# A change to a kernel

A Trainium2 kernel in raw Bass. Each change is traced through the code before it is run; then its result is given, and at the end why.

## The inputs

From the reference program:

~~~python
kernel_name = 'mk_early_fusion_embed_d1_tok_img1024_r4_794f15'
~~~

The reference program's inputs, by name, type and shape:

~~~text
x: float32 [16, 3, 96, 96]
x_txt: int32 [16, 32]
L0_tok_W: float32 [256, 768]
L0_tok_b: float32 [256]
L0_txt_weight_l: float32 [32000, 128]
L0_txt_weight_r: float32 [128, 256]
L0_attn_W_q: float32 [256, 1024]
L0_attn_W_k: float32 [256, 1024]
L0_attn_W_v: float32 [256, 1024]
L0_attn_W_gate: float32 [256, 1024]
L0_attn_b_gate: float32 [1024]
L0_attn_W_o: float32 [1024, 256]
L0_ffn_Wg: float32 [256, 8]
L0_ffn_W1: float32 [8, 256, 512]
L0_ffn_b1: float32 [8, 512]
L0_ffn_W2: float32 [8, 512, 256]
L0_ffn_b2: float32 [8, 256]
~~~

## The kernel

This version passes the check below. Parts that the changes do not touch are left out, as marked.

~~~python
from contextlib import ExitStack
import numpy as np
import concourse.bass as bass
from concourse import mybir
F32 = mybir.dt.float32
F32R = mybir.dt.float32r
I32 = mybir.dt.int32
U32 = mybir.dt.uint32
ALU = mybir.AluOpType
ACT = mybir.ActivationFunctionType
AX_X = mybir.AxisListType.X
P = 128
B, NP, NT = 16, 36, 32
T = NP + NT
TOK = B * T
D, PD = 256, 768
KE = 128
VOCAB = 32000
H, DK = 16, 64
HP = H // 2
E, FH = 8, 512
DC, PC, FC = D // P, PD // P, FH // P
HALF = TOK // 2
GB = 4
G = B // GB
GT = GB * T
HB = B // 2
U_LIMIT = 1e25
LN_EPS = 1e-5
MATS = 3
GATE, KEY, QUERY = range(MATS)
WA = MATS * DC * P
WG = WA + 1 + DC * P
VW = 2 * P
WV = DC * VW
VT = -(-TOK // P)
VC = -(-VT // 2)
VTAIL = TOK - (VT - 1) * P
IT = HP // 2
def score_parts(g):
    end, at, parts = GT * (g + 1), 0, []
# ... lines 42 to 56 left out
BN = -(-TOK // P)
OPB = (0, 1, 2, 3, 5, 4)
OW = D + E
LG = slice(P, P + E)
# ... lines 61 to 65 left out
def build(nc, x_idx, patches, w_tok, b_tok, w_l, w_r, w_attn, w_v, w_o, w_ot, w_gate, w_1, w_2, b_1, b_2, out, xrows, yrows):
    with ExitStack() as ctx:
        def sem(name):
            return ctx.enter_context(nc.semaphore(name))
        cursor = [16512]
        def sb(name, shape, dt=F32, at=None):
            c = cursor if at is None else at
            t = nc.alloc_sbuf_tensor_at(name, shape, dt, offset=c[0])
            c[0] += -(-int(np.prod(shape[1:])) * 4 // 32) * 32
            assert c[0] <= nc.sbuf_usable_end
            return t
        hT = sb("hT", [P, DC, TOK])
        at_xn = cursor[0]
        xnhi = sb("xnhi", [P, DC, TOK], F32R)
        xnlo = sb("xnlo", [P, DC, TOK], F32R)
        start_o = cursor[0]
        oT = sb("oT", [P, HP, TOK])
        wo = sb("wo", [P, HP, OW])
        end_o = cursor[0]
        causal = sb("causal", [P, sum(PW)])
        first = sb("first", [P, HALF])
        ident = sb("ident", [P, P])
        mean_w = sb("mean_w", [P, P])
        ones = sb("ones", [P, 1])
        eps = sb("eps", [P, 1])
        warm = sb("warm", [P, 1])
# ... lines 92 to 97 stand in the diff
        own = sb("own", [P, DC, P + E])
        tri = sb("tri", [P, P], F32R)
        ones_m = sb("ones_m", [P, P], F32R)
        expert_no = sb("expert_no", [P, RT, PICKS, E])
        steps = sb("steps", [P, E, BN])
# ... lines 103 to 115 left out
        before = sb("before", [P, E])
# ... lines 117 to 123 left out
        gath = sb("gath", [P, G, KE])
        gT = sb("gT", [P, B * NT])
        wr = sb("wr", [P, D])
        cursor[0] = max(cursor[0], start_w + E * WF * 4)
        start = cursor[0]
        u_g = sb("u_g", [P, TOK])
        U = sb("U", [P, TOK])
        invU = sb("invU", [P, TOK])
# ... lines 132 to 138 stand in the diff
        pb_end = cursor[0]
        start_hi = (nc.sbuf_usable_end - E * WF * 4) // 32 * 32
        assert pb_end <= start_hi
        w1hi = nc.alloc_sbuf_tensor_at("w1hi", [P, E, WF], F32R, offset=start_hi)
        cursor[0] = start_hi
        wraw = [sb(f"wraw{i}", [P, WA + 1]) for i in range(2)]
        bneg = [sb(f"bneg{i}", [P, 1]) for i in range(2)]
        whi = [sb(f"whi{i}", [P, MATS, DC, P], F32R) for i in range(2)]
        wlo = [sb(f"wlo{i}", [P, MATS, DC, P], F32R) for i in range(2)]
        wv = sb("wv", [P, DC, VW])
        wvhi = sb("wvhi", [P, DC, VW], F32R)
        wvlo = sb("wvlo", [P, DC, VW], F32R)
# ... lines 151 to 190 left out
        xg = [sb(f"xg{i}", [P, D], at=over) for i in range(XG)]
        xthi = [sb(f"xthi{i}", [P, D], F32R, at=over) for i in range(2)]
        xtlo = [sb(f"xtlo{i}", [P, D], F32R, at=over) for i in range(2)]
        hb = [sb(f"hb{i}", [P, FH], at=over) for i in range(2)]
# ... lines 195 to 201 stand in the diff
        gk = [sb(f"gk{i}", [P, TOK], at=over) for i in range(2)]
        gv = [sb(f"gv{i}", [P, TOK], at=over) for i in range(2)]
        head_sum = sb("head_sum", [P, P], at=over)
        gw = sb("gw", [P, WG], at=over)
        gneg = sb("gneg", [P, 1], at=over)
        assert over[0] <= pb_end
        assert cursor[0] <= nc.sbuf_usable_end, cursor[0]
        ps = ctx.enter_context(nc.psum_tensor("ps", [P, 8, 512], F32))
        def slot(k, n=GT):
            return ps[:, 2 * k:2 * k + 2, 0:n]
        def half(t, c, lead=()):
            return t[(slice(None),) + lead + (slice(c * HALF, (c + 1) * HALF),)].rearrange(
# ... lines 214 to 226 stand in the diff
            return ps[:, OPB[r % len(OPB)], LG]
        def token0(r):
            return min(r * P, TOK - P)
        def last_group(r):
            return (token0(r) + P - 1) // GT
        s_idx_in, s_idx, s_gath = sem("s_idx_in"), sem("s_idx"), sem("s_gath")
        s_emb_in = [sem(f"s_emb_in{i}") for i in range(EP + 1)]
        s_wr, s_wo, s_wg = sem("s_wr"), sem("s_wo"), sem("s_wg")
# ... lines 235 to 242 stand in the diff
        s_uok, s_qraw, s_a, s_qa = sem("s_uok"), sem("s_qraw"), sem("s_a"), sem("s_qa")
        s_vmm, s_vev, s_pmm, s_p, s_omm, s_o = (sem(n) for n in ("s_vmm", "s_vev", "s_pmm", "s_p", "s_omm", "s_o"))
        s_wv, s_wvhi, s_wvlo = sem("s_wv"), sem("s_wvhi"), sem("s_wvlo")
        s_okcol, s_okmm, s_ok, s_way = sem("s_okcol"), sem("s_okmm"), sem("s_ok"), sem("s_way")
        s_op, s_mom, s_std2, s_shift, s_norm, s_hrow = (
            sem(n) for n in ("s_op", "s_mom", "s_std2", "s_shift", "s_norm", "s_hrow"))
        s_pick, s_prev, s_count, s_ranked = (sem(n) for n in ("s_pick", "s_prev", "s_count", "s_ranked"))
        s_wot, s_gmean, s_own, s_wogmm, s_wog = (sem(n) for n in ("s_wot", "s_gmean", "s_own", "s_wogmm", "s_wog"))
        s_xrows, s_out = sem("s_xrows"), sem("s_out")
        s_yin, s_comb = [sem(f"s_yin{i}") for i in range(len(COMB))], sem("s_comb")
        s_scat = [sem(f"s_scat{i}") for i in range(NY)]
        s_prob, s_exps, s_share, s_place, s_entry, s_tabmm, s_owner, s_tab = (
            sem(n) for n in ("s_prob", "s_exps", "s_share", "s_place", "s_entry", "s_tabmm", "s_owner", "s_tab"))
        s_w1, s_w2, s_bias, s_w1hi, s_w1lo, s_xthi = (
            sem(n) for n in ("s_w1", "s_w2", "s_bias", "s_w1hi", "s_w1lo", "s_xthi"))
        s_gx = [sem(f"s_gx{i}") for i in range(XG)]
        s_tx, s_xt, s_up, s_hb, s_th, s_hr, s_dn, s_yb = (
            sem(n) for n in ("s_tx", "s_xt", "s_up", "s_hb", "s_th", "s_hr", "s_dn", "s_yb"))
        s_gw, s_gset, s_gproj, s_gread, s_gterm, s_gbc, s_gdone = (
            sem(n) for n in ("s_gw", "s_gset", "s_gproj", "s_gread", "s_gterm", "s_gbc", "s_gdone"))
        s_link, s_link2, s_first, s_causal = sem("s_link"), sem("s_link2"), sem("s_first"), sem("s_causal")
        block = ctx.enter_context(nc.Block())
        def early(n, count):
            return isinstance(n, int) and n < count
# ... lines 267 to 277 left out
        def _(sp):
            sp.dma_start(idx_i[:], x_idx).then_inc(s_idx_in, 16)
            for i in range(EP):
                k = slice(i * PC // EP, (i + 1) * PC // EP)
                sp.dma_start(wtok[:, k], w_tok[:, k]).then_inc(s_emb_in[i], 16)
                sp.dma_start(pt[:, 0, k], patches[0, :, k]).then_inc(s_emb_in[i], 16)
                if i == 0:
                    sp.dma_start(wr[:], w_r).then_inc(s_wr, 16)
# ... lines 286 to 295 stand in the diff
                sp.dma_start(wo[:, :, o:o + P], w_o[:, :, m * P:(m + 1) * P]).then_inc(s_wo, 16)
            sp.dma_start(b1[:], b_1).then_inc(s_bias, 16)
            def load_value_weights(k):
                sp.wait_ge(s_wvlo, k)
                sp.dma_start(wv[:], w_v[k]).then_inc(s_wv, 16)
            load_value_weights(1)
            for hp in range(1, HP):
                if hp + 1 < HP:
                    sp.wait_ge(s_wlo, hp)
                    sp.dma_start(wraw[(hp + 1) % 2][:], w_attn[hp + 1, :, 0:WA + 1]).then_inc(s_wload[(hp + 1) % 2], 16)
                k = hp // 2 + 1
                if hp % 2 and k + 1 < IT:
                    load_value_weights(k + 1)
                for e in (hp - 1,) if hp < HP - 1 else (hp - 1, hp):
                    sp.dma_start(w1[:, e], w_1[:, e]).then_inc(s_w1, 16)
            sp.wait_ge(s_ok, 1)
            in_range = sp.value_load(ok_sum[0:1, 0:1], min_val=0, max_val=P)
            with sp.If(in_range < P):
                with sp.Fori(0, HP) as hp:
                    sp.wait_ge(s_gdone, hp + 1)
                    sp.dma_start(gw[:], w_attn[bass.ds(hp, 1)].rearrange("o p n -> (o p) n")
                                 ).then_inc(s_gw, 16)
            sp.wait_ge(s_way, 1)
            sp.wait_ge(s_o, 4 * HP)
            sp.dma_start(w2[:], w_2).then_inc(s_w2, 16)
            sp.dma_start(b2[:], b_2.to_broadcast([P, E * D])).then_inc(s_bias, 16)
            for r in range(RT):
                sp.wait_ge(s_norm, r + 1)
                p0 = DUP if r == RT - 1 else 0
                for i in range(PICKS):
                    at = i * TOK + token0(r)
                    sp.dma_start(xrows[at + p0:at + P], xrow[p0:P, r]).then_inc(s_xrows, 16)
            sp.wait_ge(s_xrows, 16 * PICKS * RT)
            for i in range(NY):
                sp.wait_ge(s_scat[i], 16 * len(range(i, NB, NY)))
# ... lines 331 to 336 left out
            for n, (r0, r1) in enumerate(COMB):
                sp.wait_ge(s_comb, n + 1)
# ... lines 339 to 341 left out
                else:
                    sp.dma_start(out[r0 * P:TOK], yin[DUP:P, 1, r0]).then_inc(s_out, 16)
            sp.wait_ge(s_out, 16 * len(COMB))
        def three(pe, outs, pairs):
            for n, dst in enumerate(outs):
                for i, (shi, slo, mhi, mlo) in enumerate(pairs):
                    pe.matmul(dst, slo, mhi[n], start=(i == 0), stop=False)
                    pe.matmul(dst, shi, mlo[n], start=False, stop=False)
                    last = pe.matmul(dst, shi, mhi[n], start=False, stop=(i == len(pairs) - 1))
# ... lines 351 to 358 stand in the diff
                        pe.wait_ge(s_emb_in[EP], 16)
# ... lines 360 to 429 stand in the diff
                    first_values(2 + mat)
            def first_values(j):
                if j >= 2:
                    pe.wait_ge(s_vev, j - 1)
                value_tiles(j, 4 + j % 2)
            def value_tiles(j, bank):
                for q in range(2 if j < VC - 1 else 1):
                    r = 2 * j + q
                    w = P if r < VT - 1 else VTAIL
                    tok = slice(r * P, r * P + w)
# ... lines 440 to 445 left out
            def values(k, j):
                pe.wait_ge(s_wvlo, k + 1)
                pe.wait_ge(s_vev, VC * k + j)
                value_tiles(j, 6)
            def pair_scores(a, par, g, bank=4):
                pe.wait_ge(s_qa, 2 * a + 1 + g // 2)
# ... lines 452 to 477 left out
            def pair_step(hp):
                par, chunks = hp % 2, value_chunks(hp)
                def chunk(at):
                    if at in chunks:
                        values(hp // 2 + 1, chunks[at])
                pe.wait_ge(s_wlo, hp + 1)
                if early(hp, 2):
                    pe.wait_ge(s_exp, 2)
                    pe.wait_ge(s_ku, 2)
                pe.wait_ge(s_qraw, 2 * hp - 1)
                project(hp, par, GATE, 0)
                pe.wait_ge(s_qraw, 2 * hp)
                project(hp, par, GATE, 1)
                if early(hp, 2):
                    pe.wait_ge(s_vev, VC)
                else:
                    mix(hp - 2, par, G - 1)
                pair_scores(hp - 1, 1 - par, 0)
                pe.wait_ge(s_exp, 2 * hp + 1)
                project(hp, par, KEY, 0)
                chunk(1)
                pe.wait_ge(s_exp, 2 * hp + 2)
                project(hp, par, KEY, 1)
                mix(hp - 1, 1 - par, 0)
                chunk(2)
                pair_scores(hp - 1, 1 - par, 1)
                pe.wait_ge(s_ku, 2 * hp + 1)
                project(hp, par, QUERY, 0)
                chunk(3)
                mix(hp - 1, 1 - par, 1)
                pair_scores(hp - 1, 1 - par, 2)
                chunk(4)
                pe.wait_ge(s_ku, 2 * hp + 2)
                project(hp, par, QUERY, 1)
# ... lines 512 to 530 stand in the diff
            pe.wait_ge(s_okcol, 1)
            pe.wait_ge(s_vev, VC * IT)
            pe.matmul(ps[0:1, 6, 0:1], ok_col[:, 0:1], ones[:, 0:1], start=True, stop=True).then_inc(s_okmm, 1)
            def out_part(r, a0, a1):
                tok, bank = slice(token0(r), token0(r) + P), OPB[r % len(OPB)]
                if a0 == 0 and r >= len(OPB):
# ... lines 537 to 543 left out
            pe.wait_ge(s_wo, 16 * DC)
            pe.wait_ge(s_qraw, 2 * HP)
# ... lines 546 to 583 left out
            with pe.If(in_range < P):
                for r in range(4):
                    tok = slice(token0(r), token0(r) + P)
# ... lines 587 to 658 left out
            def turn_h(b, par):
                pe.wait_ge(s_hb, b + 1)
                if not early(b, 2):
                    pe.wait_ge(s_hr, b - 1)
                for j in range(FC):
                    last = pe.transpose(ps[:, 3 + par, j * P:(j + 1) * P], hb[par][:, j * P:(j + 1) * P], ident[:])
                last.then_inc(s_th, 1)
# ... lines 666 to 711 left out
        def _(act):
            def embed_patches(c):
                act.wait_ge(s_patch_mm, c + 1)
                for m in range(DC):
                    last = act.activation(
                        hT[:, m, c * HALF:(c + 1) * HALF].rearrange("p (b t) -> p b t", t=T)[:, :, 0:NP],
# ... lines 718 to 732 stand in the diff
                act.wait_ge(s_wload[par], wload)
                if not early(hp, 2):
                    act.wait_ge(s_proj, 2 * MATS * (hp - 1))
                act.activation(whi[par][:].rearrange("p a b n -> p (a b n)"), wraw[par][:, 0:WA], ACT.Copy)
                act.activation(bneg[par][:], wraw[par][:, WA:WA + 1], ACT.Copy, scale=-1.0).then_inc(s_whi, 1)
            def split_values(k):
                act.wait_ge(s_wv, 16 * k + 16)
                if not early(k, 1):
                    act.wait_ge(s_vmm, VC * k)
                act.activation(wvhi[:], wv[:], ACT.Copy).then_inc(s_wvhi, 1)
            def evacuate_gate(hp, par, c):
                tok = slice(c * HALF, (c + 1) * HALF)
                act.wait_ge(s_whi, hp + 1)
                act.wait_ge(s_proj, proj_done(hp, GATE, c))
                if not early(hp, 1):
                    act.wait_ge(s_scan, 2 * hp - 1 + c)
                later = u_g[:, tok].rearrange("p (b t) -> p b t", t=T)[:, :, 1:T]
                act.activation(u_g[:, tok].rearrange("p (j b t) -> p j b t", j=2, t=T)[:, :, :, 1:T],
                               slot(proj_slot(hp, GATE, c)).rearrange("p j (b t) -> p j b t", t=T)[:, :, :, 1:T],
                               ACT.Exp, bias=bneg[par][:], scale=-1.0).then_inc(s_exp, 1)
                act.wait_ge(s_exp, 2 * hp + 1 + c)
                act.activation(later, later, ACT.Copy, bias=1.0).then_inc(s_u, 1)
# ... lines 755 to 759 left out
            def evacuate_values(k, j, bank=6):
                act.wait_ge(s_vmm, VC * k + j + 1)
                if j < VC - 1:
                    act.activation(vt[k % 2][:, 2 * j:2 * j + 2].rearrange("p q d -> p (q d)"), ps[:, bank, :], ACT.Copy
                                   ).then_inc(s_vev, 1)
                else:
                    act.activation(vt[k % 2][0:VTAIL, 2 * j], ps[0:VTAIL, bank, 0:VW], ACT.Copy).then_inc(s_vev, 1)
# ... lines 767 to 770 left out
            def pair_step(hp):
                par, chunks = hp % 2, value_chunks(hp)
                def chunk(at):
                    if at in chunks:
                        evacuate_values(hp // 2 + 1, chunks[at])
                evacuate_gate(hp, par, 0)
                evacuate_gate(hp, par, 1)
                if not early(hp, 2):
                    evacuate_o(hp - 2, G - 1)
                if hp + 1 < HP:
                    split_pair(hp + 1, 1 - par, 16 * ((hp + 1) // 2 + 1))
                chunk(1)
                evacuate_o(hp - 1, 0)
                chunk(2)
                evacuate_q(hp, 0)
                chunk(3)
                evacuate_o(hp - 1, 1)
                chunk(4)
                evacuate_q(hp, 1)
                evacuate_o(hp - 1, 2)
                chunk(5)
            def split_expert(e):
                act.activation(w1hi[:, e], w1[:, e], ACT.Copy).then_inc(s_w1hi, 1)
            act.wait_ge(s_const, 4)
# ... lines 795 to 814 stand in the diff
            evacuate_values(0, 3, 5)
            evacuate_q(0, 1)
            evacuate_values(0, 4, 4)
            for hp in range(1, HP):
                if hp == 1 or (hp % 2 == 0 and hp // 2 + 1 < IT):
                    split_values(hp // 2 + 1)
# ... lines 821 to 846 left out
            def relu(b, par):
# ... lines 848 to 852 left out
                for j in range(FC):
                    col = b1[:, bass.ds(e, 1), j:j + 1].rearrange("p o n -> p (o n)")
                    last = act.activation(hr[par][:, j * P:(j + 1) * P], ps[:, 3 + par, j * P:(j + 1) * P], ACT.Relu,
                                          bias=col)
# ... lines 857 to 861 left out
            def normalise_of(r):
                act.wait_ge(s_shift, r + 1)
                act.activation(xrow[:, r].rearrange("p (c n) -> p c n", n=P), summed(r), ACT.Identity, bias=shift[:, r:r + 1],
                               scale=rstd_r[:, r:r + 1]).then_inc(s_norm, 1)
# ... lines 866 to 888 left out
        def _(dve):
            links = [0]
            def link(ins):
                links[0] += 1
                ins.then_inc(s_link, 1)
                dve.wait_ge(s_link, links[0])
            dve.wait_ge(s_idx_in, 16)
            link(dve.tensor_copy(idx_f[:], idx_i[:]))
            link(dve.tensor_scalar(idx_n[:], idx_f[:], 0.0, float(VOCAB), ALU.is_lt, ALU.mult))
# ... lines 898 to 942 stand in the diff
                if not early(hp, 1):
                    dve.wait_ge(s_a, 4 * hp - 2 + 2 * c)
                dve.tensor_tensor_scan(U[:, c * HALF:(c + 1) * HALF], u_g[:, c * HALF:(c + 1) * HALF], first[:],
                                       1.0, ALU.mult, ALU.add).then_inc(s_scan, 1)
            def decay_keys(hp, par, c):
                dve.wait_ge(s_scan, 2 * hp + c + 1)
                dve.wait_ge(s_proj, proj_done(hp, KEY, c))
                if c == 0 and not early(hp, 2):
                    dve.wait_ge(s_pmm, 4 * hp - 4)
                dve.tensor_tensor(half(kU[par][:, 0:TOK], c), slot(proj_slot(hp, KEY, c)), half(U, c), ALU.mult).then_inc(s_ku, 1)
            def in_bounds(hp):
                dve.wait_ge(s_uok, hp + 1)
                dve.scalar_tensor_tensor(u_ok[:], U[:].rearrange("p (b t) -> p b t", t=T)[:, :, T - 1], U_LIMIT,
                                         u_ok[:], ALU.is_le, ALU.mult).then_inc(s_uok, 1)
            def invert(hp, g):
                if not early(hp, 1):
                    dve.wait_ge(s_qa, 2 * hp - 1 + g // 2)
                dve.reciprocal(invU[:, g * GT:(g + 1) * GT], U[:, g * GT:(g + 1) * GT]).then_inc(s_a, 1)
            def mask(a, g, bank=4):
                dve.wait_ge(s_pmm, 4 * a + g + 1)
# ... lines 963 to 967 left out
            def pair_step(hp, par):
                scan(hp, 0)
                mask(hp - 1, 0)
                scan(hp, 1)
                decay_keys(hp, par, 0)
                decay_keys(hp, par, 1)
                in_bounds(hp)
                invert(hp, 0)
                mask(hp - 1, 1)
                invert(hp, 1)
                mask(hp - 1, 2)
# ... lines 979 to 997 stand in the diff
            for c in range(2):
                scan(0, c)
                decay_keys(0, 0, c)
            in_bounds(0)
            for g in range(G):
# ... lines 1003 to 1012 left out
            def general():
                dve.wait_ge(s_o, 4 * HP)
                dve.wait_ge(s_qa, 2 * HP)
# ... lines 1016 to 1208 left out
        def _(pool):
# ... lines 1210 to 1214 left out
            pool.affine_select(out=ident[:], in_=ident[:], compare_op=ALU.not_equal, fill=1.0, base=0,
                               pattern=[[-1, P]], channel_multiplier=1).then_inc(s_const, 1)
            pool.wait_ge(s_idx, 1)
            for g in range(G):
                pool.indirect_dma_start(out=gath[:, g, :], out_offset=None, in_=w_l,
                                        in_offset=bass.IndirectOffsetOnAxis(ap=idx_u[:, g:g + 1], axis=0),
                                        bounds_check=VOCAB - 1).then_inc(s_gath, 16)
# ... lines 1222 to 1232 left out
            pool.wait_ge(s_causal, 1)
            for g in range(G):
                for r, t0, t1, at in PARTS[g][0:2]:
                    to = PAT[g] + at + t1 - t0
# ... lines 1237 to 1242 stand in the diff
            iota(expert_no[:], [[0, RT], [0, PICKS], [1, E]], 0)
            iota(steps[:], [[0, E], [P, BN]], 0)
            iota(block_start[:], [[P, NB]], 0)
            iota(block_no[:], [[1, NB], [0, E]], 0)
            iota(place[:], [[1, P]], 0)
            iota(row_no[:, 0:RT - 1], [[P, RT - 1], [TOK, PICKS]], 1, 1)
# ... lines 1249 to 1254 left out
            pool.wait_ge(s_link2, 2)
            pool.memset(steps[:, :, 0:1], -1.0)
            pool.memset(row_no[0:DUP, RT - 1], 0.0)
# ... lines 1258 to 1286 stand in the diff
            for hp in range(1, HP):
                if hp % 2 == 0 and hp // 2 + 1 < IT:
                    split_values(hp // 2 + 1)
                pair_step(hp, hp % 2, tail=hp == HP - 1)
            pool.wait_ge(s_w1, 16 * E)
            for e in range(E):
                pool.wait_ge(s_w1hi, e + 1)
                pool.tensor_tensor(w1lo[:, e], w1[:, e], w1hi[:, e].bitcast(F32), ALU.subtract).then_inc(s_w1lo, 1)
            def gather(b):
                if b >= XG:
                    pool.wait_ge(s_tx, b - XG + 1)
                pool.indirect_dma_start(out=xg[b % XG][:], out_offset=None, in_=xrows,
                                        in_offset=bass.IndirectOffsetOnAxis(ap=gather_u[:, b:b + 1], axis=0),
                                        bounds_check=PICKS * TOK - 1).then_inc(s_gx[b % XG], 16)
# ... lines 1301 to 1315 left out
def kernel(x, x_txt, L0_tok_W, L0_tok_b, L0_txt_weight_l, L0_txt_weight_r, L0_attn_W_q, L0_attn_W_k, L0_attn_W_v,
# ... lines 1317 to 1322 left out
    def rows(w, n):
        w = a(w)
        return w.reshape(n, P, w.shape[-1]).transpose(1, 0, 2)
# ... lines 1326 to 1328 left out
    arrays = {
        "x_idx": c(a(x_txt).reshape(G, P).T),
        "patches": c(runs.transpose(0, 3, 2, 1)),
        "w_tok": c(rows(a(L0_tok_W).T, PC)),
        "b_tok": c(a(L0_tok_b).reshape(DC, P).T),
        "w_l": c(a(L0_txt_weight_l)),
        "w_r": c(a(L0_txt_weight_r)),
# ... lines 1336 to 1342 stand in the diff
        "b_1": c(a(L0_ffn_b1).reshape(E, FC, P).transpose(2, 0, 1)),
        "b_2": a(L0_ffn_b2).reshape(1, E * D),
    }
    nc = bacc.Bacc("TRN2", target_bir_lowering=False, num_devices=1)
    ins = {n: nc.dram_tensor(n, v.shape, mybir.dt.from_np(v.dtype), kind="ExternalInput").ap()
# ... lines 1348 to 1354 left out
~~~

## The check

Each version is built for the chip and then run in the instruction-level simulator with its race detector on. The run must end, and the outputs must be finite and agree with the reference within bounds. A version can fail by a data race, a semaphore race, a deadlock, NaN or inf, wrong values, a read of memory that it has not written, or a refusal by the build. The simulator fills memory that was never written with NaN and refuses most reads of bytes that still belong to an earlier tile.

## Change 1, to the kernel above

~~~diff
--- before.py
+++ after.py
@@ -92,6 +92,10 @@
         btok = sb("btok", [P, DC])
         u_ok = sb("u_ok", [P, B])
         ok_col = sb("ok_col", [P, 1])
+        spread1 = [sb(f"spread1{i}", [P, 6]) for i in range(2)]
+        moments1 = sb("moments1", [P, VT, 2])
+        std1 = sb("std1", [P, VT])
+        rstd1 = sb("rstd1", [P, VT])
         ok_sum = sb("ok_sum", [1, 1], I32)
         b1 = sb("b1", [P, E, FC])
         wg = sb("wg", [P, DC, E])
@@ -132,7 +136,6 @@
         qraw = sb("qraw", [P, TOK])
         kU = [sb(f"kU{i}", [P, VT * P]) for i in range(2)]
         ln_end = cursor[0]
-        at_xc = cursor[0]
         qA = [sb(f"qA{i}", [P, TOK]) for i in range(2)]
         vt = [sb(f"vt{i}", [P, VT, VW]) for i in range(2)]
         pb = [sb(f"pb{i}", [P, 2, max(PW)]) for i in range(2)]
@@ -195,7 +198,6 @@
         hr = [sb(f"hr{i}", [P, FH], at=over) for i in range(2)]
         yb = [sb(f"yb{i}", [P, D], at=over) for i in range(NY)]
         assert over[0] <= end_o, (over[0], end_o)
-        xc = nc.alloc_sbuf_tensor_at("xc", [P, 2, DC, HALF], F32, offset=at_xc)
         over = [start]
         gx = sb("gx", [P, DC, TOK], at=over)
         gq, ga, gsum, gprod = (sb(n, [P, TOK], at=over) for n in ("gq", "ga", "gsum", "gprod"))
@@ -214,13 +216,17 @@
                 "p (j n) -> p j n", j=2)
         def banks(t):
             return t.rearrange("p (j n) -> p j n", j=2)
-        def squares(c):
-            return oT[:, DC * c:DC * (c + 1), 0:HALF]
-        def rstd(c):
-            return oT[:, 2 * DC + c, 0:HALF]
-        def deviation_at(c):
-            return oT[:, 2 * DC + 2 + c, 0:HALF]
-        wot = oT[:, 0:4, HALF:HALF + 512]
+        wot = oT[:, 0:DC, 0:HP * P]
+        def stream_tile(i):
+            return oT[:, DC + i, 0:D]
+        def tile_bank(r):
+            return r if r < 4 else 5 + (r - 4) % 3
+        def tile_tokens(r):
+            return P if r < VT - 1 else VTAIL
+        def turned(r):
+            return ps[:, tile_bank(r), D:2 * D].rearrange("p (m t) -> p m t", t=P)[:, :, 0:tile_tokens(r)]
+        def tile_of(t, r):
+            return t[:, :, r * P:r * P + tile_tokens(r)]
         def summed(r):
             return ps[:, OPB[r % len(OPB)], 0:2 * (P + E)].rearrange("p (c n) -> p c n", n=P + E)[:, :, 0:P]
         def gated(r):
@@ -235,8 +241,8 @@
         s_const = sem("s_const")
         s_gt_mm, s_gt = sem("s_gt_mm"), sem("s_gt")
         s_patch_mm, s_text_mm, s_emb, s_txt = sem("s_patch_mm"), sem("s_text_mm"), sem("s_emb"), sem("s_txt")
-        s_mean, s_xc, s_sq, s_var, s_std = sem("s_mean"), sem("s_xc"), sem("s_sq"), sem("s_var"), sem("s_std")
-        s_rstd, s_xn, s_xnhi, s_xnlo = sem("s_rstd"), sem("s_xn"), sem("s_xnhi"), sem("s_xnlo")
+        s_hturn, s_mom1, s_std, s_xn, s_xturn = (sem(n) for n in ("s_hturn", "s_mom1", "s_std", "s_xn", "s_xturn"))
+        s_xnhi, s_xnlo, s_whi0 = sem("s_xnhi"), sem("s_xnlo"), sem("s_whi0")
         s_wload = [sem("s_wload0"), sem("s_wload1")]
         s_whi, s_wlo = sem("s_whi"), sem("s_wlo")
         s_proj, s_exp, s_u, s_scan, s_ku = sem("s_proj"), sem("s_exp"), sem("s_u"), sem("s_scan"), sem("s_ku")
@@ -286,10 +292,9 @@
                     sp.dma_start(btok[:], b_tok).then_inc(s_wr, 16)
                     sp.dma_start(wg[:], w_gate).then_inc(s_wg, 16)
             sp.dma_start(pt[:, 1], patches[1]).then_inc(s_emb_in[EP], 16)
-            for hp in range(2):
-                sp.dma_start(wraw[hp][:], w_attn[hp, :, 0:WA + 1]).then_inc(s_wload[hp], 16)
-                if hp == 0:
-                    sp.dma_start(wv[:], w_v[0]).then_inc(s_wv, 16)
+            sp.dma_start(wraw[0][:], w_attn[0, :, 0:WA + 1]).then_inc(s_wload[0], 16)
+            sp.dma_start(wv[:], w_v[0]).then_inc(s_wv, 16)
+            sp.dma_start(wraw[1][:], w_attn[1, :, 0:WA + 1]).then_inc(s_wload[1], 16)
             sp.dma_start(wot, w_ot).then_inc(s_wot, 16)
             for m in range(DC):
                 o = m * (P + E)
@@ -351,8 +356,8 @@
             return last
         @block.tensor
         def _(pe):
-            def embed_patches(c):
-                for k in range(PC):
+            def embed_patches(c, steps):
+                for k in steps:
                     if c == 0 and k % (PC // EP) == 0:
                         pe.wait_ge(s_emb_in[k // (PC // EP)], 32)
                     if c == 1 and k == 0:
@@ -360,70 +365,88 @@
                     for m in range(DC):
                         last = pe.matmul(ps[:, 4 * c + m, 0:HB * NP], wtok[:, k, m * P:(m + 1) * P],
                                          pt[:, c, k, :], start=(k == 0), stop=(k == PC - 1))
-                last.then_inc(s_patch_mm, 1)
+                if k == PC - 1:
+                    last.then_inc(s_patch_mm, 1)
+            def turn_gathered():
+                pe.wait_ge(s_const, 5)
+                pe.wait_ge(s_gath, 16 * G)
+                for g in range(G):
+                    last = pe.transpose(ps[:, 7, g * P:(g + 1) * P], gath[:, g, :], ident[:])
+                last.then_inc(s_gt_mm, 1)
             def embed_text(c):
-                if c == 0:
-                    pe.wait_ge(s_const, 5)
-                    pe.wait_ge(s_gath, 16 * G)
-                    for g in range(G):
-                        last = pe.transpose(ps[:, 7, g * P:(g + 1) * P], gath[:, g, :], ident[:])
-                    last.then_inc(s_gt_mm, 1)
-                    pe.wait_ge(s_gt, 1)
-                    pe.wait_ge(s_wr, 32)
+                pe.wait_ge(s_gt, 1)
+                pe.wait_ge(s_wr, 32)
                 for m in range(DC):
                     last = pe.matmul(ps[:, 4 * c + 2 + m, 0:HB * NT], wr[:, m * P:(m + 1) * P],
                                      gT[:, c * HB * NT:(c + 1) * HB * NT], start=True, stop=True)
                 last.then_inc(s_text_mm, 1)
-            def mean(c):
+            def turn_h(r):
+                c, w = r // 4 if r < 4 else 1, tile_tokens(r)
                 pe.wait_ge(s_emb, c + 1)
                 pe.wait_ge(s_txt, c + 1)
-                for j in range(2):
-                    for m in range(DC):
-                        last = pe.matmul(ps[:, 4 * c + j, 0:GT], mean_w[:], half(hT, c, (m,))[:, j, :],
-                                         start=(m == 0), stop=(m == DC - 1))
-                last.then_inc(s_mean, 1)
-            def variance(c):
-                pe.wait_ge(s_sq, c + 1)
-                for j in range(2):
-                    for m in range(DC):
-                        last = pe.matmul(ps[:, 4 * c + j, 0:GT], mean_w[:], banks(squares(c)[:, m, :])[:, j, :],
-                                         start=(m == 0), stop=(m == DC - 1))
-                last.then_inc(s_var, 1)
+                if r >= 7:
+                    pe.wait_ge(s_xnlo, r - 2)
+                for m in range(DC):
+                    last = pe.transpose(ps[0:w, tile_bank(r), m * P:(m + 1) * P], hT[:, m, r * P:r * P + w], ident[:])
+                last.then_inc(s_hturn, 1)
+            def turn_normed(r):
+                w = tile_tokens(r)
+                pe.wait_ge(s_xn, r + 1)
+                for m in range(DC):
+                    last = pe.transpose(turned(r)[:, m, :], stream_tile(r % 2)[0:w, m * P:(m + 1) * P], ident[0:w, 0:w])
+                last.then_inc(s_xturn, 1)
             def gate_means():
                 pe.wait_ge(s_wg, 16)
-                pe.wait_ge(s_txt, 1)
                 for m in range(DC):
-                    last = pe.matmul(ps[:, 2, 0:E], mean_w[:], wg[:, m, :], start=(m == 0), stop=(m == DC - 1))
+                    last = pe.matmul(ps[:, 6, 0:E], mean_w[:], wg[:, m, :], start=(m == 0), stop=(m == DC - 1))
                 last.then_inc(s_gmean, 1)
-            def gate_of_heads():
-                pe.wait_ge(s_own, 1)
+            def gate_of_heads(a0, a1):
                 pe.wait_ge(s_wot, 16)
-                for a in range(HP):
+                for a in range(a0, a1):
                     for m in range(DC):
-                        last = pe.matmul(ps[:, 2, (1 + a) * E:(2 + a) * E], wot[:, 2 * m + a // 4, a % 4 * P:(a % 4 + 1) * P],
+                        last = pe.matmul(ps[:, 4, a * E:(a + 1) * E], wot[:, m, a * P:(a + 1) * P],
                                          own[:, m, P * (1 - m):P * (1 - m) + E], start=(m == 0), stop=(m == DC - 1))
-                last.then_inc(s_wogmm, 1)
+                if a1 == HP:
+                    last.then_inc(s_wogmm, 1)
             def keep_warm(n, bank):
                 for _ in range(n):
                     pe.matmul(ps[:, bank, :], mean_w[:], first[:, 0:512], start=True, stop=True)
-            def project(hp, par, mat, c):
+            def project(hp, par, mat, c, parts=(0, 1)):
                 k = proj_slot(hp, mat, c)
                 pairs = [(whi[par][:, mat, m, :], wlo[par][:, mat, m, :],
-                          [half(xnhi, c, (m,))[:, j, :] for j in range(2)],
-                          [half(xnlo, c, (m,))[:, j, :] for j in range(2)]) for m in range(DC)]
-                three(pe, [ps[:, 2 * k + j, 0:GT] for j in range(2)], pairs).then_inc(s_proj, 1)
-            def first_projections():
+                          [half(xnhi, c, (m,))[:, j, :] for j in parts],
+                          [half(xnlo, c, (m,))[:, j, :] for j in parts]) for m in range(DC)]
+                last = three(pe, [ps[:, 2 * k + j, 0:GT] for j in parts], pairs)
+                if 1 in parts:
+                    last.then_inc(s_proj, 1)
+            def first_half():
                 pe.wait_ge(s_wlo, 1)
-                pe.wait_ge(s_xnlo, 1)
-                project(0, 0, GATE, 0)
+                turn_h(4)
+                turn_h(5)
+                pe.wait_ge(s_xnlo, 3)
+                project(0, 0, GATE, 0, (0,))
+                turn_h(6)
+                turn_normed(4)
+                pe.wait_ge(s_xnlo, 4)
+                project(0, 0, KEY, 0, (0,))
+                turn_normed(5)
+                turn_h(7)
+                gate_of_heads(0, 4)
+                turn_normed(6)
+                turn_h(8)
+                gate_of_heads(4, HP)
+                turn_normed(7)
+                pe.wait_ge(s_xnlo, 5)
+                project(0, 0, GATE, 0, (1,))
+                turn_normed(8)
+                project(0, 0, KEY, 0, (1,))
                 pe.wait_ge(s_wog, 1)
-                project(0, 0, KEY, 0)
-                project(0, 0, QUERY, 0)
-                pe.wait_ge(s_std, 2)
                 pe.wait_ge(s_wvlo, 1)
                 first_values(0)
+                pe.wait_ge(s_xnlo, VT)
+                project(0, 0, QUERY, 0)
                 first_values(1)
-                pe.wait_ge(s_xnlo, 2)
+            def second_half():
                 for mat, read in ((GATE, s_exp), (KEY, s_ku), (QUERY, s_qraw)):
                     pe.wait_ge(read, 1)
                     project(0, 0, mat, 1)
@@ -512,19 +535,28 @@
                 mix(hp - 1, 1 - par, 2)
                 pair_scores(hp - 1, 1 - par, 3)
                 chunk(5)
-            embed_patches(0)
-            embed_patches(1)
+            embed_patches(0, range(PC))
+            turn_gathered()
+            gate_means()
+            embed_patches(1, (0,))
             embed_text(0)
+            embed_patches(1, (1,))
+            pe.wait_ge(s_own, 1)
             embed_text(1)
-            mean(0)
-            mean(1)
-            gate_means()
-            pe.wait_ge(s_const, 6)
-            variance(0)
-            variance(1)
-            keep_warm(3, 7)
-            gate_of_heads()
-            first_projections()
+            turn_h(0)
+            turn_h(1)
+            embed_patches(1, (2,))
+            turn_h(2)
+            turn_normed(0)
+            embed_patches(1, (3,))
+            turn_h(3)
+            turn_normed(1)
+            embed_patches(1, (4,))
+            turn_normed(2)
+            embed_patches(1, (5,))
+            turn_normed(3)
+            first_half()
+            second_half()
             for hp in range(1, HP):
                 pair_step(hp)
             mix(HP - 2, 0, G - 1)
@@ -718,15 +750,23 @@
                         ps[:, 4 * c + m, 0:HB * NP].rearrange("p (b t) -> p b t", t=NP),
                         ACT.Identity, bias=btok[:, m:m + 1])
                 last.then_inc(s_emb, 1)
-            def square(c):
-                act.wait_ge(s_xc, c + 1)
-                act.activation(squares(c), xc[:, c], ACT.Square).then_inc(s_sq, 1)
-            def deviation(c):
-                act.wait_ge(s_var, c + 1)
-                act.activation(banks(deviation_at(c)), slot(2 * c), ACT.Sqrt, bias=eps[:]).then_inc(s_std, 1)
-            def split_stream(c):
-                act.wait_ge(s_xn, c + 1)
-                act.activation(xnhi[:, :, c * HALF:(c + 1) * HALF], xc[:, c], ACT.Copy).then_inc(s_xnhi, 1)
+            def embed_text(c):
+                act.wait_ge(s_text_mm, c + 1)
+                for m in range(DC):
+                    last = act.activation(
+                        hT[:, m, c * HALF:(c + 1) * HALF].rearrange("p (b t) -> p b t", t=T)[:, :, NP:T],
+                        ps[:, 4 * c + 2 + m, 0:HB * NT].rearrange("p (b t) -> p b t", t=NT), ACT.Copy)
+                last.then_inc(s_txt, 1)
+            def deviation(r):
+                w = tile_tokens(r)
+                act.wait_ge(s_mom1, r + 1)
+                act.activation(std1[0:w, r:r + 1], moments1[0:w, r, 1:2], ACT.Sqrt, bias=eps[0:w]).then_inc(s_std, 1)
+            def split_stream(r):
+                act.wait_ge(s_xturn, r + 1)
+                act.activation(tile_of(xnhi, r), turned(r), ACT.Copy).then_inc(s_xnhi, 1)
+            def keep_gate_of_heads():
+                act.wait_ge(s_wogmm, 1)
+                act.activation(wo[:, :, LG], ps[:, 4, 0:HP * E].rearrange("p (a e) -> p a e", e=E), ACT.Copy).then_inc(s_wog, 1)
             def load_table(func):
                 act.activation(warm[:], eps[:], func)
             def split_pair(hp, par, wload):
@@ -795,20 +835,35 @@
             load_table(ACT.Sqrt)
             act.wait_ge(s_wr, 32)
             embed_patches(0)
-            embed_patches(1)
-            split_pair(0, 0, 16)
-            split_values(0)
-            square(0)
-            square(1)
+            embed_text(0)
+            embed_text(1)
             deviation(0)
             deviation(1)
+            deviation(2)
+            split_stream(0)
+            deviation(3)
+            split_stream(1)
+            split_stream(2)
+            embed_patches(1)
+            split_stream(3)
+            act.wait_ge(s_wload[0], 16)
+            act.activation(bneg[0][:], wraw[0][:, WA:WA + 1], ACT.Copy, scale=-1.0).then_inc(s_whi, 1)
+            deviation(4)
+            deviation(5)
+            split_stream(4)
+            deviation(6)
+            split_stream(5)
+            deviation(7)
+            split_stream(6)
+            deviation(8)
+            split_stream(7)
             load_table(ACT.Exp)
+            split_stream(8)
+            keep_gate_of_heads()
+            evacuate_gate(0, 0, 0)
             split_pair(1, 1, 16)
-            split_stream(0)
-            evacuate_gate(0, 0, 0)
-            split_stream(1)
+            evacuate_values(0, 0, 4)
             evacuate_q(0, 0)
-            evacuate_values(0, 0, 4)
             evacuate_values(0, 1, 5)
             evacuate_gate(0, 0, 1)
             evacuate_values(0, 2, 4)
@@ -898,45 +953,35 @@
             link(dve.tensor_tensor(idx_f[:], idx_f[:], idx_n[:], ALU.add))
             dve.tensor_scalar(idx_u[:], idx_f[:], 0.0, float(VOCAB - 1), ALU.max, ALU.min).then_inc(s_idx, 1)
             dve.memset(u_ok[:], 1.0).then_inc(s_uok, 1)
+            for i in range(2):
+                dve.memset(kU[i][:, TOK:VT * P], 0.0)
+                dve.memset(vt[i][VTAIL:P, VT - 1], 0.0)
             dve.wait_ge(s_gt_mm, 1)
             dve.tensor_copy(gT[:], ps[:, 7, :]).then_inc(s_gt, 1)
-            def embed_text(c):
-                dve.wait_ge(s_text_mm, c + 1)
-                for m in range(DC):
-                    last = dve.tensor_copy(
-                        hT[:, m, c * HALF:(c + 1) * HALF].rearrange("p (b t) -> p b t", t=T)[:, :, NP:T],
-                        ps[:, 4 * c + 2 + m, 0:HB * NT].rearrange("p (b t) -> p b t", t=NT))
-                last.then_inc(s_txt, 1)
-            def centre(c):
-                dve.wait_ge(s_mean, c + 1)
-                dve.wait_ge(s_emb, c + 1)
-                dve.wait_ge(s_txt, c + 1)
-                for m in range(DC):
-                    last = dve.tensor_tensor(banks(xc[:, c, m, :]), half(hT, c, (m,)), slot(2 * c), ALU.subtract)
-                last.then_inc(s_xc, 1)
             def centre_gate():
                 dve.wait_ge(s_gmean, 1)
                 dve.wait_ge(s_const, 5)
                 for m in range(DC):
                     dve.tensor_copy(own[:, m, E * m:E * m + P], ident[:])
-                    last = dve.tensor_tensor(own[:, m, P * (1 - m):P * (1 - m) + E], wg[:, m, :], ps[:, 2, 0:E], ALU.subtract)
+                    last = dve.tensor_tensor(own[:, m, P * (1 - m):P * (1 - m) + E], wg[:, m, :], ps[:, 6, 0:E], ALU.subtract)
                 last.then_inc(s_own, 1)
-            def keep_gate_of_heads():
-                dve.wait_ge(s_wogmm, 1)
-                dve.wait_ge(s_wo, 16 * DC)
-                dve.tensor_copy(wo[:, :, LG], ps[:, 2, E:(1 + HP) * E].rearrange("p (a e) -> p a e", e=E)).then_inc(s_wog, 1)
-            def normalise(c):
-                dve.wait_ge(s_std, c + 1)
-                dve.reciprocal(rstd(c), deviation_at(c)).then_inc(s_rstd, 1)
-                dve.wait_ge(s_rstd, c + 1)
-                dve.wait_ge(s_sq, c + 1)
-                for m in range(DC):
-                    last = dve.tensor_tensor(xc[:, c, m, :], xc[:, c, m, :], rstd(c), ALU.mult)
-                last.then_inc(s_xn, 1)
-            def split_stream(c):
-                dve.wait_ge(s_xnhi, c + 1)
-                tok = slice(c * HALF, (c + 1) * HALF)
-                dve.tensor_tensor(xnlo[:, :, tok], xc[:, c], xnhi[:, :, tok].bitcast(F32), ALU.subtract
+            def take_moments_of(r):
+                w = tile_tokens(r)
+                dve.wait_ge(s_hturn, r + 1)
+                link(dve.bn_stats(spread1[r % 2][0:w], ps[0:w, tile_bank(r), 0:D]))
+                dve.bn_aggr(moments1[0:w, r], spread1[r % 2][0:w]).then_inc(s_mom1, 1)
+            def normalise(r):
+                w = tile_tokens(r)
+                dve.wait_ge(s_std, r + 1)
+                link(dve.reciprocal(rstd1[0:w, r:r + 1], std1[0:w, r:r + 1]))
+                if r >= 2:
+                    dve.wait_ge(s_xturn, r - 1)
+                dve.wait_ge(s_mom1, r + 1)
+                dve.tensor_scalar(stream_tile(r % 2)[0:w], ps[0:w, tile_bank(r), 0:D], moments1[0:w, r, 0:1],
+                                  rstd1[0:w, r:r + 1], ALU.subtract, ALU.mult).then_inc(s_xn, 1)
+            def split_stream(r):
+                dve.wait_ge(s_xnhi, r + 1)
+                dve.tensor_tensor(tile_of(xnlo, r), turned(r), tile_of(xnhi, r).bitcast(F32), ALU.subtract
                                   ).then_inc(s_xnlo, 1)
             def scan(hp, c):
                 dve.wait_ge(s_u, 2 * hp + c + 1)
@@ -979,19 +1024,25 @@
                 invert(hp, 2)
                 invert(hp, 3)
                 mask(hp - 1, 3)
-            embed_text(0)
-            embed_text(1)
-            centre(0)
-            centre(1)
             centre_gate()
-            normalise(0)
-            keep_gate_of_heads()
-            split_stream(0)
-            normalise(1)
-            split_stream(1)
-            for i in range(2):
-                dve.memset(kU[i][:, TOK:VT * P], 0.0)
-                dve.memset(vt[i][VTAIL:P, VT - 1], 0.0)
+            for r in range(4):
+                take_moments_of(r)
+                if r >= 1:
+                    normalise(r - 1)
+                if r >= 2:
+                    split_stream(r - 2)
+            normalise(3)
+            split_stream(2)
+            split_stream(3)
+            for r in range(4, VT):
+                take_moments_of(r)
+                if r >= 5:
+                    normalise(r - 1)
+                if r >= 6:
+                    split_stream(r - 2)
+            normalise(VT - 1)
+            split_stream(VT - 2)
+            split_stream(VT - 1)
             dve.wait_ge(s_const, 6)
             dve.tensor_scalar(causal[:].bitcast(I32), causal[:], -1.0, None, ALU.mult)
             dve.wait_ge(s_first, 1)
@@ -1237,6 +1288,35 @@
                     last = keep_from(causal[:, to - 2 * T:to].rearrange("p (b t) -> p b t", t=T),
                                      [[-T, 2], [0, T]], r * P - (t1 - 2 * T), 1)
             last.then_inc(s_const, 1)
+            def split_pair(hp, par):
+                if not early(hp, 1):
+                    pool.wait_ge(s_whi, hp + 1)
+                pool.tensor_tensor(wlo[par][:].rearrange("p a b n -> p (a b n)"), wraw[par][:, 0:WA],
+                                   whi[par][:].bitcast(F32).rearrange("p a b n -> p (a b n)"), ALU.subtract
+                                   ).then_inc(s_wlo, 1)
+            def scale_q(hp, par):
+                for c in range(2):
+                    pool.wait_ge(s_qraw, 2 * hp + 1 + c)
+                    pool.wait_ge(s_a, 4 * hp + 2 + 2 * c)
+                    if c == 0 and not early(hp, 2):
+                        pool.wait_ge(s_pmm, 4 * hp - 4)
+                    tok = slice(c * HALF, (c + 1) * HALF)
+                    pool.tensor_tensor(qA[par][:, tok], qraw[:, tok], invU[:, tok], ALU.mult).then_inc(s_qa, 1)
+            def pair_step(hp, par, tail=False):
+                if not tail:
+                    split_pair(hp + 1, 1 - par)
+                scale_q(hp, par)
+            def split_values(k):
+                pool.wait_ge(s_wvhi, k + 1)
+                pool.tensor_tensor(wvlo[:], wv[:], wvhi[:].bitcast(F32), ALU.subtract).then_inc(s_wvlo, 1)
+            pool.wait_ge(s_wload[0], 16)
+            pool.tensor_copy(whi[0][:].rearrange("p a b n -> p (a b n)"), wraw[0][:, 0:WA]).then_inc(s_whi0, 1)
+            pool.wait_ge(s_whi0, 1)
+            split_pair(0, 0)
+            pool.memset(u_g[:].rearrange("p (b t) -> p b t", t=T)[:, :, 0:1], 0.0).then_inc(s_first, 1)
+            pool.wait_ge(s_wv, 16)
+            pool.tensor_copy(wvhi[:], wv[:]).then_inc(s_wvhi, 1)
+            split_values(0)
             def iota(t, pattern, base, step=0):
                 return pool.iota(t, pattern=pattern, base=base, channel_multiplier=step,
                                  allow_small_or_imprecise_dtypes=True)
@@ -1258,29 +1338,6 @@
             pool.memset(expert_no[0:DUP, RT - 1], -1.0)
             pool.affine_select(out=tri[:], in_=tri[:], compare_op=ALU.is_gt, fill=0.0, base=0,
                                pattern=[[1, P]], channel_multiplier=-1).then_inc(s_const, 1)
-            def split_pair(hp, par):
-                pool.wait_ge(s_whi, hp + 1)
-                pool.tensor_tensor(wlo[par][:].rearrange("p a b n -> p (a b n)"), wraw[par][:, 0:WA],
-                                   whi[par][:].bitcast(F32).rearrange("p a b n -> p (a b n)"), ALU.subtract
-                                   ).then_inc(s_wlo, 1)
-            def scale_q(hp, par):
-                for c in range(2):
-                    pool.wait_ge(s_qraw, 2 * hp + 1 + c)
-                    pool.wait_ge(s_a, 4 * hp + 2 + 2 * c)
-                    if c == 0 and not early(hp, 2):
-                        pool.wait_ge(s_pmm, 4 * hp - 4)
-                    tok = slice(c * HALF, (c + 1) * HALF)
-                    pool.tensor_tensor(qA[par][:, tok], qraw[:, tok], invU[:, tok], ALU.mult).then_inc(s_qa, 1)
-            def pair_step(hp, par, tail=False):
-                if not tail:
-                    split_pair(hp + 1, 1 - par)
-                scale_q(hp, par)
-            def split_values(k):
-                pool.wait_ge(s_wvhi, k + 1)
-                pool.tensor_tensor(wvlo[:], wv[:], wvhi[:].bitcast(F32), ALU.subtract).then_inc(s_wvlo, 1)
-            split_pair(0, 0)
-            pool.memset(u_g[:].rearrange("p (b t) -> p b t", t=T)[:, :, 0:1], 0.0).then_inc(s_first, 1)
-            split_values(0)
             split_pair(1, 1)
             split_values(1)
             scale_q(0, 0)
@@ -1336,7 +1393,7 @@
         "w_attn": np.concatenate(mats, axis=2),
         "w_v": c(a(L0_attn_W_v).reshape(DC, P, IT, VW).transpose(2, 1, 0, 3)),
         "w_o": c(rows(L0_attn_W_o, HP)),
-        "w_ot": c(rows(a(L0_attn_W_o).T, DC).reshape(P, 4, 512)),
+        "w_ot": c(rows(a(L0_attn_W_o).T, DC)),
         "w_gate": c(rows(L0_ffn_Wg, DC)),
         "w_1": c(a(L0_ffn_W1).reshape(E, DC, P, FH).transpose(2, 0, 1, 3).reshape(P, E, WF)),
         "w_2": c(a(L0_ffn_W2).reshape(E, FC, P, D).transpose(2, 0, 1, 3).reshape(P, E, WF)),
~~~

### Trace

1. Hunks in order.
- New SBUF tiles `spread1`, `moments1`, `std1`, `rstd1`; `xc` and `at_xc` removed.
- `wot` becomes `oT[:, 0:DC, 0:HP * P]`. `stream_tile(i)` is `oT[:, 2+i, 0:256]`. `tile_bank` gives 0,1,2,3,5,6,7,5,6. `turned` uses columns 256:512 of that bank.
- Semaphores: per-tile `s_hturn, s_mom1, s_std, s_xn, s_xturn`, plus `s_whi0`.
- SP: the same loads of `wraw[0]`, `wv`, `wraw[1]`, unrolled.
- PE: patches embedded in steps; `turn_gathered`, `turn_h`, `turn_normed`; `gate_means` in bank 6; `gate_of_heads` in bank 4; `project` in parts; `first_half`, `second_half`; `keep_warm(3,7)` call dropped.
- ACT: takes `embed_text` and `keep_gate_of_heads`; `split_pair(0,0,16)` shrinks to the `bneg[0]` activation; `split_values(0)` goes.
- DVE: per-tile moments, normalise and split; `kU`/`vt` pad memsets moved early.
- Pool: produces `whi[0]` and `wvhi` for 0, ahead of the iotas; `split_pair` skips `s_whi` for hp 0.
- Host: `w_ot` without the reshape.

2. Shapes. TOK = 16*68 = 1088, VT = 9, VTAIL = 64, HALF = 544, HP*P = 1024 ≤ 1088. `rows(W_o.T, DC)` gives [128, 2, 1024], matching `wot`. The old index `2*m + a//4, a%4` and the new `m, a*P` name the same elements. The stream tiles take rows 2 and 3 of `oT`, disjoint from rows 0 and 1. The new tiles add well under 1 KiB per partition.

3. Could early transposes hit a bank still being read? `turn_h(0)` and `turn_h(1)` write banks 0 and 1 after `s_emb` 1. `turn_h(2)` and `turn_h(3)` write banks 2 and 3 after `s_txt` 1. Bank 7 (gathered) is read before `s_gt` 1, and bank 6 (gate means) before `s_own` 1, both ahead of `embed_text(1)`. Tiles 4, 5, 6 go to 5, 6, 7 after `s_emb` 2 and `s_txt` 2. Tile 7 reuses bank 5 after `s_xnlo` 5, tile 8 reuses bank 6 after `s_xnlo` 6. The Trainium skill's PSUM page puts collisions at bank × quadrant, and these waits cover whole banks. This closes.

4. Do interleaved groups lose accumulation? `embed_patches(1, (k,))` keeps banks 4 and 5 open while other work goes to 0–3, 6 and 7. `gate_of_heads` in bank 4 runs after `s_emb` 2, with each two-matmul group complete before the next `start`. `s_patch_mm` is raised only where `k == PC - 1`. This closes.

5. Token coverage of the projections. Part 0 covers tokens 0:272, tiles 0–2, under `s_xnlo` 3. Part 1 covers 272:544, tiles 2–4, under `s_xnlo` 5. QUERY waits for 9. `proj_slot` is left out, so its banks cannot be confirmed. `s_proj` rises once per whole projection, in the old order GATE, KEY, QUERY.

6. Deadlock by hand. Tile 0: PE `turn_h(0)`, DVE moments, ACT `deviation(0)`, DVE `normalise(0)`. PE does `turn_h(2)` before `turn_normed(0)`, so ACT's `deviation(2)` meets `s_mom1` 3 before `split_stream(0)`. Middle: `turn_h(7)` needs `s_xnlo` 5, the DVE split of tile 4 in trip r=6. That needs `s_hturn` 7 and `s_xturn` 5, both issued before it. Last: DVE trip 8 needs `s_hturn` 9, and `turn_h(8)` needs `s_xnlo` 6 from trip 7. `turn_normed(7)` and `turn_normed(8)` follow. ACT reaches `embed_patches(1)` after split 2, and PE's last patch step follows only `turn_normed(2)`. No cycle.

7. Engine operands. `bn_stats` reads PSUM into six SBUF values. `normalise` has one PSUM tensor and two fp32 [P,1] scalars of one dtype. `split_stream` on DVE has one PSUM and one SBUF input. Tile 8 transposes use `ident[0:w, 0:w]` with w=64. The Vector page's warning on same-engine read-after-write is met by `link(...)` after `bn_stats` and after `reciprocal`, and by `s_mom1` for the moments. Rewriting `stream_tile(r % 2)` waits for `s_xturn` r−1. This closes.

8. `keep_gate_of_heads` lost its `s_wo` wait. It writes columns 128:136 of each `wo` row; the DMAs write 0:128 and 136:264. They are disjoint. Its source bank 4 is reused by `first_values(0)` only after `s_wog` 1. `evacuate_o` overwrites `oT` after ACT has waited for `s_wogmm` and all nine `s_xturn`. This closes.

9. Pad memsets. They moved ahead because `xc` no longer lies over `vt`. `vt` rows 64:128 of tile 8 are disjoint from ACT's `0:VTAIL`. No printed alias conflicts.

10. `s_wvhi` now rises from Pool first and ACT second. ACT's `split_values(1)` waits `s_wv` 32, from an SP DMA that waits `s_wvlo` 1, which Pool raises after the first `s_wvhi`. The two increments are ordered.

11. Who still reads `wraw[0]` when SP reloads it? SP at hp=1 does `sp.wait_ge(s_wlo, hp)`, that is ≥ 1, then `sp.dma_start(wraw[(hp + 1) % 2][:], w_attn[hp + 1, :, 0:WA + 1])`. This writes all of `wraw[0]`, column WA included. Before, ACT read `wraw[0]` for both `whi` and `bneg`, raised `s_whi`, and Pool's `split_pair(0, 0)` waited for `s_whi` 1 before raising `s_wlo` 1. So `s_wlo` 1 covered the `bneg` read.

12. Now Pool waits only `s_wload[0]` 16, copies to `whi[0]`, waits its own `s_whi0`, and skips the other wait by `if not early(hp, 1)`. `s_wlo` 1 therefore covers only Pool's reads. ACT's remaining read, `act.activation(bneg[0][:], wraw[0][:, WA:WA + 1], ...)`, stands after `embed_patches(1)` and `split_stream(3)`.

13. Does another SP wait restore the order? SP's earlier printed wait is `s_wvlo` 1 in `load_value_weights(1)`. It comes from Pool after `s_wv` 16, `s_wvhi` (Pool's own) and the `u_g` memset. None depends on `s_whi`, `s_std` or anything ACT does after `bneg`. The `wo`, `wot` and `b1` loads have no waits. `s_whi` 1 is awaited only by ACT itself in `evacuate_gate`; Pool's `s_whi` 2 wait comes with `split_pair(1, 1)`, after `s_wlo` 1. So the DMA write of pair 2's column WA and ACT's read of pair 0's are unordered. If the DMA lands first, `bneg[0]` is also the wrong bias.

14. The ACT wait on `s_wload[0]` ≥ 16 is likewise unordered with the second load's increments. That load is issued only after Pool has seen 16, so the threshold is already met. The memory conflict is the primary fault.

15. Weighing: banks, counts, shapes and waits of the new pipeline close as far as printed. The missing edge from ACT's `bneg[0]` read to SP's reload of `wraw[0]` does not close. It exists whatever the timing, so a detector that follows semaphore order should report it, even if the read usually comes first. The forecast is a data race on `wraw[0]` column WA.

Verdict before the run: it fails with a data race (chance of passing: 14 in 100).

### Result

The version failed with a data race.

~~~text
RaceCondition: Single-core race (core 0)
READ(wraw0_113) without proper synchronization with prior op WRITE(wraw0_113) that updates s_wload0 to 32, but this READ only waited on s_wload0 >= 16. The prior op is SDMA packets on HWDGE queue of SP (qSPDynamicHW) engines 0,1,2,3,4,5,6,7,8,9,10,11,12,13,14,15 (#19 on engine 0).
Prior Instruction I-209 :  SP DMACopy wait:S[s_wlo]>=1 out=[dt.float32@wraw0_113_set:[[769, 128], [1, 769]]] in=[dt.float32@w_attn_set+262400:[[1025, 128], [1, 769]]] queue=qSPDynamicHW mode=Copy oob_is_err=True cce_op=AluOpType.bypass single_packet=False ant_dge_precooked=True  update:S[s_wload0]+=16
Current Instruction I-3388 : ACT Activation wait:S[s_wload0]>=16 out=[dt.float32@bneg0_115_set:[[1, 128], [1, 1]]] in=[dt.float32@wraw0_113_set+768:[[769, 128], [1, 1]], 0, -1, 0] func=ActivationFunctionType.Copy  update:S[s_whi]++1
~~~

## Trying a fix

Steps 11 to 13 found this fault: I-209, SP's reload of `wraw0_113` behind `s_wlo` >= 1, is unordered with I-3388, ACT's `bneg[0]` read behind `s_wload0` >= 16. SP must also wait for `s_whi`, which that read raises; one SP line also guards the later `w1` loads.

~~~diff
--- before.py
+++ after.py
@@ -308,4 +308,5 @@
                 if hp + 1 < HP:
                     sp.wait_ge(s_wlo, hp)
+                    sp.wait_ge(s_whi, hp)
                     sp.dma_start(wraw[(hp + 1) % 2][:], w_attn[hp + 1, :, 0:WA + 1]).then_inc(s_wload[(hp + 1) % 2], 16)
                 k = hp // 2 + 1
~~~

For pair 2 the reload now follows ACT's `bneg[0]` read, so the second `s_wload0` increment follows the old wait too. ACT reaches that read with loads issued earlier, so no cycle appears. The wait also puts the `w1` loads after both embeddings, which matters if `w1` likely shares bytes with their operands. Remaining risk lies in left-out lines, such as `proj_slot` and aliases of the stream tiles, which the first message may have hidden. Chance of passing: 79 in 100.

The patched version passed the check.

The pass confirms that ordering SP behind ACT's `s_whi` increment removes the race. The second reason given for the patch is wrong: the `w1` loads need no guard from it. SP's first `w1` load already stands behind `load_value_weights(2)`, which waits for `s_wvlo` 2. Pool raises that only after its `split_pair(1, 1)` has waited for `s_whi` 2, and ACT raises that after both embeddings. Whether `w1` shares bytes with the embedding operands is a guess at left-out lines, and nothing here turns on it. The patch cures the fault, and gives up only the overlap of pair 2's reload with ACT's work up to the bias read; it was not run on a chip. For later pairs it adds no order, since Pool's `split_pair` waits for `s_whi` before it raises `s_wlo`.

## Why change 1 failed

The deciding rule comes from the code: an overwrite needs a semaphore chain from every reader of the old bytes on another engine, and a chain from one engine's reads says nothing of another's unless it also passes through the other engine after its read.

Before the change Pool's `split_pair(0, 0)` supplied ACT's part of that chain by waiting for `s_whi` 1 before it raised `s_wlo`.

A chip could be harmed: the Trainium skill's architecture page has engines synchronize only through semaphores, so the reload can land first and `bneg[0]` takes pair 2's bias column.

The trace in hindsight. The forecast was right. Steps 11 to 13 decided it, with the pair, column and missing edge that the message bears out.

Step 9 is false in "because `xc` no longer lies over `vt`". `xc` took 2·2·544·4 = 8704 bytes from `at_xc`, and the two `qA` tiles that start there take 2·4352 = 8704 bytes. It lay over `qA`, never over `vt`. The step's finding on disjoint rows stands.

Step 7 is too wide in "Tile 8 transposes use `ident[0:w, 0:w]`". That holds for `turn_normed(8)`; `turn_h(8)` reads 128 partitions of `hT` and takes the whole `ident[:]`. Nothing in the failure rests on it.

Step 14 is right that the second load is unordered with ACT's wait. Its increments do follow the 16 that the wait counts, through Pool, so they make no semaphore race of their own; the conflict over the bytes is the whole fault. The patched version orders them after the wait as well.

In this simulator run the message has the write as the prior op. Step 5 left the projection banks open because `proj_slot` is not printed. The patched version raises no complaint there in the simulator.

To carry over. When one reader of a reloaded buffer moves to another engine or skips a wait, check that the semaphore guarding the reload still follows every remaining read, down to a single bias column.
